# A change to a kernel

A Trainium2 kernel in raw Bass. Each change is traced through the code before it is run; then its result is given, and at the end why.

## The inputs

From the reference program:

~~~python
kernel_name = 'mk_decoder_preln_d1_seqx_r4_96f840'
~~~

The reference program's inputs, by name, type and shape:

~~~text
x: float32 [4, 512, 512]
itok_BxS_13_99985: int32 [4, 512]
ctx_2048: float32 [4, 512, 512]
L0_attn_Wr: float32 [512, 512]
L0_attn_br: float32 [512]
L0_attn_Wk: float32 [512, 512]
L0_attn_bk: float32 [512]
L0_attn_Wv: float32 [512, 512]
L0_attn_bv: float32 [512]
L0_attn_Wg: float32 [512, 512]
L0_attn_bg: float32 [512]
L0_attn_Wo: float32 [512, 512]
L0_attn_bo: float32 [512]
L0_attn_ln_g: float32 [512]
L0_attn_ln_b: float32 [512]
L0_attn_maa_k: float32 [512]
L0_attn_maa_v: float32 [512]
L0_attn_maa_r: float32 [512]
L0_attn_maa_g: float32 [512]
L0_attn_time_decay: float32 [32]
L0_attn_time_faaaa: float32 [32]
L0_ffn_w_fc: float32 [2048, 512]
L0_ffn_w_proj: float32 [512, 2048]
~~~

## The kernel

This version passes the check below. Parts that the changes do not touch are left out, as marked.

~~~python
import math
from contextlib import ExitStack
import numpy as np
import concourse.bass as bass
from concourse import mybir
F32 = mybir.dt.float32
F32R = mybir.dt.float32r
I32 = mybir.dt.int32
I8 = mybir.dt.int8
U32 = mybir.dt.uint32
ALU = mybir.AluOpType
ACT = mybir.ActivationFunctionType
X = mybir.AxisListType.X
ds = bass.ds
P = 128
B, T, C = 4, 512, 512
H, N = 32, 16
Q = 64
NCH = T // Q
G = C // P
TT = T // P
NT = B * TT
E = 4
# ... lines 24 to 32 left out
SHRINKS = np.linspace(0.4, 1.0, 16).astype(np.float32)[10:]
NS = len(SHRINKS)
# ... lines 35 to 40 stand in the diff
    pass
def bc(ap, *shape):
    return ap.to_broadcast([P, *shape])
def allocate(nc, ctx):
    k = Shared()
    def sb(name, shape, dt=F32):
        return ctx.enter_context(nc.sbuf_tensor(name, [P, *shape], dt))
# ... lines 48 to 57 left out
    k.W = [ctx.enter_context(nc.psum_tensor(f"work{i}", [P, 512], F32)) for i in range(4)]
    k.A = [ctx.enter_context(nc.psum_tensor(f"scores{i}", [P, 512], F32)) for i in range(4)]
    def dram(name, shape, dt=F32):
        return nc.dram_tensor(name, shape, dt).ap()
    k.rkvg = dram("rkvg", [4, B, G, P, T])
# ... lines 63 to 65 left out
    k.fc_deq = dram("fc_deq", [HID, C])
    k.proj_deq = dram("proj_deq", [C, HID])
    return k
def allocate_time_mix(nc, ctx, k):
    def sb(name, shape, dt=F32):
        return ctx.enter_context(nc.sbuf_tensor(name, [P, *shape], dt))
    k.wb = sb("wb", [G, Q])
    k.wkv = sb("wkv", [H, N])
# ... lines 74 to 79 stand in the diff
    def __init__(self, nc, ctx):
        def sem(kind):
            return ctx.enter_context(nc.semaphore("q_" + kind))
        self.w_loaded0, self.w_loaded1, self.stored, self.consts = sem("w_loaded0"), sem("w_loaded1"), sem("stored"), sem("consts")
        self.base_step, self.scaled, self.a_ready, self.t_ready = sem("base_step"), sem("scaled"), sem("a_ready"), sem("t_ready")
        self.d_ready, self.sq_ready, self.err_ready = sem("d_ready"), sem("sq_ready"), sem("err_ready")
# ... lines 86 to 98 stand in the diff
        self.d = [sb(f"d{i}", [qb, BLK]) for i in range(2)]
        if y_of is None:
            self.y = sb("y", [qb, BLK])
        self.err, self.cand = sb("err", [NS, qb]), sb("cand", [NS, qb])
        self.base = [sb(f"base{i}", [qb]) for i in range(2)]
        self.rbase = [sb(f"rbase{i}", [qb]) for i in range(2)]
        self.amax, self.least, self.pick = sb("amax", [qb]), sb("least", [qb]), sb("pick", [qb])
        self.scale, self.rscale = sb("scale", [qb]), sb("rscale", [qb])
    def signals(self, s):
        self.w_loaded0, self.w_loaded1, self.stored, self.consts = s.w_loaded0, s.w_loaded1, s.stored, s.consts
# ... lines 109 to 113 left out
    def magnitudes(self, j):
# ... lines 115 to 128 left out
    def store(self, sp, dst, n):
        sp.wait_ge(self.deq_ready, n + 1 + self.DEQ)
        sp.dma_start(dst, self.out(n).rearrange("p b e -> p (b e)")).then_inc(self.stored, 16)
# ... lines 132 to 169 left out
    def round_clip(self, dve, n):
        v = self.nc.vector
        dve.wait_ge(self.y_ready, n + 1 + self.Y)
        v.tensor_scalar(self.out(n), self.out(n), float(QMAX), -float(QMAX), ALU.min, ALU.max).then_inc(self.rounded, 1)
        dve.wait_ge(self.rounded, 2 * n + 1)
        v.tensor_scalar(self.out(n), self.out(n), MAGIC, MAGIC, ALU.add, ALU.subtract).then_inc(self.rounded, 1)
# ... lines 176 to 192 left out
    def to_base(self, pool, n, j):
# ... lines 194 to 196 left out
        self.nc.gpsimd.tensor_tensor(self.magnitudes(j), self.w[j][:], bc(self.rbase[j][:].unsqueeze(2), self.blocks, BLK), ALU.mult).then_inc(self.scaled, 1)
    def to_grid(self, pool, n, j):
        pool.wait_ge(self.pick_step, 6 * n + 6 + self.PICK)
        if self.y_of is None:
            pool.wait_ge(self.stored, 16 * n + self.STORED)
        self.nc.gpsimd.tensor_tensor(self.out(n), self.w[j][:], bc(self.rscale[:].unsqueeze(2), self.blocks, BLK), ALU.mult).then_inc(self.y_ready, 1)
    def from_grid(self, pool, n):
        pool.wait_ge(self.rounded, 2 * n + 2)
        self.nc.gpsimd.tensor_tensor(self.out(n), self.out(n), bc(self.scale[:].unsqueeze(2), self.blocks, BLK), ALU.mult).then_inc(self.deq_ready, 1)
PROJ_NEXT = [("q_base", 2), ("ln",), ("tr",), ("xt",), ("xx",), ("mix", 4), ("mix", 5), ("q_mag", 2)]
PROJ_FIRST = [("ln",), ("tr",), ("xt",), ("xx",), ("weights",), ("mix", 4), ("mix", 5), ("q_base", 2), ("q_mag", 2)]
PROJ_STEPS = [
    ("proj", 0), ("q_shrink", 0, 0), ("mix", 2), ("q_shrink", 0, 1), ("evac", 0, 0), ("q_shrink", 0, 2), ("proj", 1), ("mix", 3),
    ("evac", 0, 1), ("q_shrink", 0, 3), ("ln",), ("evac", 1, 0), ("q_shrink", 0, 4),
    ("evac", 1, 1), ("q_shrink", 0, 5), ("tr",), ("proj", 2), ("xt",), ("q_base", 1), ("q_pick", 0), ("q_grid", 0),
    ("q_mag", 1), ("xx",), ("mix", 4), ("q_round", 0), ("q_shrink", 1, 0), ("evac", 2, 0), ("q_deq", 0), ("proj", 3),
    ("q_shrink", 1, 1), ("evac", 2, 1), ("q_shrink", 1, 2), ("mix", 5), ("evac", 3, 0), ("q_shrink", 1, 3),
# ... lines 214 to 229 stand in the diff
        head_of, lam_of = sb("head_of", [8]), sb("lam_of", [G, 8])
        tok = sb("tok", [P], I32, p=NT)
# ... lines 232 to 234 left out
        onehot, prefix, slot_e = sb("onehot", [E, NT]), sb("prefix", [E, NT]), sb("slot_e", [E, NT])
        ones16 = sb("ones16", [NT])
        counts = sb("counts", [2, E])
# ... lines 238 to 273 stand in the diff
                sp.wait_ge(xT_filled, 4 * b + 4)
                sp.dma_start(xt[:], x_v[ds(b, 1)].rearrange("o p t c -> p (o t) c")).then_inc(x_loaded, 16)
            def load_w(i):
                sp.dma_start(w_nat[i][:], weights[i].rearrange("(g p) i -> p g i", p=P)).then_inc(w_in[i], 16)
            def load_tile(b, j):
                q.load(sp, w_v[ds(2 * b + j, 1)].rearrange("o p x -> p (o x)"), 2 * b + j, j)
            def zero_rows(b):
                sp.dma_start(sorted_v[ds(b, 1)].rearrange("o p t d -> p (o t) d"),
                             zeros[:].unsqueeze(1).to_broadcast([P, SLOT_TILES // B, C])).then_inc(zeroed, 16)
            def store(b, m):
# ... lines 284 to 290 stand in the diff
                store(b, 0)
                store(b, 1)
                if more:
                    load_tile(b + 1, 0)
# ... lines 295 to 304 stand in the diff
                load_w(i)
            load_tile(0, 0)
# ... lines 307 to 309 left out
            sp.wait_ge(zeros_ready, 1)
# ... lines 311 to 319 stand in the diff
        def _(pool):
# ... lines 321 to 355 left out
            g.memset(xT[:, :, 0:1], 0.0).then_inc(xT_zero, 1)
# ... lines 357 to 364 stand in the diff
                        q.to_base(pool, 2 * b + arg[0], arg[0] % 2)
                    elif step == "q_grid":
                        q.to_grid(pool, 2 * b + arg[0], arg[0])
                    elif step == "q_deq":
# ... lines 369 to 374 left out
        def _(act):
            s = nc.scalar
            def weight_copies(lo, hi):
                for u in range(lo, hi):
                    w, ic = divmod(u, G)
                    dst = wo if w == 4 else wt[w]
                    act.wait_ge(wt_filled, u + 1)
                    s.activation(dst[:, ic, :], k.W[u % 4][:], ACT.Copy).then_inc(wt_done, 1)
            def steps(b, script):
                for step, *arg in script:
# ... lines 385 to 388 left out
                    elif step == "ln":
                        act.wait_ge(stat_step, 9 * b + 9 + 9)
                        s.activation(std[:], mv[:, :, 1], ACT.Sqrt, bias=k.eps[:, 0:1]).then_inc(std_ready, 1)
                    elif step == "xt":
                        for ic in range(G):
                            act.wait_ge(xT_filled, 4 * b + 4 + ic + 1 + 4)
                            act.wait_ge(mixed, 16 * b + 16 + 16)
# ... lines 396 to 407 stand in the diff
            act.dma_start(lam_all[:], a["time_decay"].partition_broadcast(P)).then_inc(heads_in, 16)
            act.dma_start(u_all[:], a["time_faaaa"].partition_broadcast(P)).then_inc(heads_in, 16)
            act.sem_inc(proj_filled, 16)
            act.sem_inc(proj_done, 8)
# ... lines 412 to 422 left out
                s.activation(k.wm[:, hp, :], dpos[:], ACT.Exp, scale=lam_pair[:, hp:hp + 1]).then_inc(tables, 1)
# ... lines 424 to 430 stand in the diff
            done = [0]
# ... lines 432 to 536 left out
        def _(pe):
            t = nc.tensor
            def weight_transposes(lo, hi):
                for u in range(lo, hi):
                    w, ic = divmod(u, G)
                    if ic == 0:
                        pe.wait_ge(w_in[w], 16)
                    if u >= 4:
                        pe.wait_ge(wt_done, u - 3)
                    for oc in range(G):
                        if w == 2:
                            m = t.matmul(k.W[u % 4][:, P * oc:P * oc + P], w_nat[w][:, oc, P * ic:P * ic + P],
                                         centre[:], start=True, stop=True)
                        else:
                            m = t.transpose(k.W[u % 4][:, P * oc:P * oc + P], w_nat[w][:, oc, P * ic:P * ic + P], k.ident[:])
                    m.then_inc(wt_filled, 1)
            def steps(b, script):
                for step, *arg in script:
                    if step == "tr":
                        pe.wait_ge(xn_ready, 4 * b + 4 + 4)
                        for ic in range(G):
                            if not (isinstance(b, int) and b < 0):
                                pe.wait_ge(proj_done, 16 * b + 4 + ic + 1 + 8)
                            for tt in range(TT):
                                m = t.transpose(k.A[ic][:, P * tt:P * tt + P], xt[:, tt, P * ic:P * ic + P], k.ident[:])
                            m.then_inc(xT_filled, 1)
                    elif step == "weights":
# ... lines 564 to 569 stand in the diff
                        banks = (k.W, k.A)[m % 2]
                        for oc in range(G):
                            pe.wait_ge(proj_done, 16 * b + 4 * m - 8 + oc + 1 + 8)
                            if m == 3 and not (isinstance(b, int) and b == B - 1):
                                pe.wait_ge(xT_ready, 4 * b + 4 + oc + 1)
# ... lines 575 to 577 left out
                            mm.then_inc(proj_filled, 1)
            pe.sem_inc(xT_filled, 4)
            pe.wait_ge(const_step, N_CONST)
            pe.wait_ge(eid_ready, 1)
            t.transpose(k.W[2][:, 0:NT], eid_row[:], k.ident[0:NT, 0:NT]).then_inc(small_mm, 1)
            pe.wait_ge(vecs_in, 16 * 10)
            t.transpose(k.W[3][:, 0:10 * G], vecs[:], k.ident[0:10 * G, 0:10 * G]).then_inc(small_mm, 1)
            pe.wait_ge(tot_ready, 1)
            t.matmul(k.W[1][:, 0:E], tri[:], tiles[:], start=True, stop=True).then_inc(small_mm, 1)
            t.matmul(k.W[1][:, E:2 * E], ones[:], tiles[:], start=True, stop=True).then_inc(small_mm, 1)
            pe.wait_ge(cols_ready, 1)
            t.matmul(k.W[0][:, 0:G], centre[:], k.cols[:, BV, :], start=True, stop=True).then_inc(small_mm, 1)
            steps(-1, PROJ_FIRST)
            pe.wait_ge(wt_done, WO)
# ... lines 592 to 600 stand in the diff
        ahead = word.endswith("+")
        name = word.rstrip("+")
        kind = name.rstrip("0123456789_")
# ... lines 604 to 614 stand in the diff
    sqr1_1 ysq2 kbd1+ vbd1+ pos1_3 sqr1_2 ysq3 turn0 grstd2 turn1 pos1_4 turn2 grstd3 turn3 mag0+ sqr1_3 turn4 sqr1_4 pos1_5
    vn0+ kbd2+ sqr1_5 pos0_0+ pos0_1+ uT0+ sqr0_0+ vn1+ pos0_2+ sqr0_1+ kbd3+ pos0_3+ vbd2+ pos0_4+ rstd turn5 turn6 turn7
# ... lines 617 to 623 stand in the diff
    err0_5+ zn0+ gated0+ sums0_4+ kn3+ sums0_5+ attm3_0+ pick0+
""")
PE_ORDER = order("""
    sc3 vT3 var1 u3 y2 kT0+ y3 turn0 var2 sc0+ var3 turn1 turn2 turn3 turn4 vT0+ sc1+ wo0 u0+ vT1+ wo1 wo2 kT1+ wo3 turn5
# ... lines 628 to 638 stand in the diff
            return ctx.enter_context(nc.semaphore("at_" + name))
        rkv, gate = two("u_rkv", [3, T]), two("u_gate", [T])
        rw = two("rw", [T])
        def part(zone, i, n):
            return zone[:, n * i:n * i + n]
        rm = [part(zone_hi, i, 4 * T).rearrange("p (j c t) -> p j c t", j=4, c=NCH) for i in range(2)]
        attm = [part(zone_hi, 2 + i, 4 * T).rearrange("p (c j t) -> p c j t", c=NCH, j=4) for i in range(2)]
        kbd = [part(zone_lo, i, 2 * T).rearrange("p (c a t) -> p c a t", c=NCH, a=2) for i in range(2)]
# ... lines 647 to 659 stand in the diff
        kn_filled, kn_ready, vn_filled, vn_ready = sem("kn_filled"), sem("kn_ready"), sem("vn_filled"), sem("vn_ready")
        u_filled, u_ready, scanned = sem("u_filled"), sem("u_ready"), sem("scanned")
        y_filled, yc_ready, sq_ready, var_filled, gvar_ln, grstd = sem("y_filled"), sem("yc_ready"), sem("sq_ready"), sem("var_filled"), sem("gvar_ln"), sem("grstd")
        zn_ready, gated = sem("zn_ready"), sem("gated")
        wo_filled, x_loaded, xb_ready, x1_ready, x1_stored = sem("wo_filled"), sem("x_loaded"), sem("xb_ready"), sem("x1_ready"), sem("x1_stored")
        stat_step, var_ln, rstd_ready, h_ready, slots_now = sem("stat_step"), sem("var_ln"), sem("rstd_ready"), sem("h_ready"), sem("slots_now")
        turned, at_hi_ready, at_lo_ready = sem("turned"), sem("at_hi_ready"), sem("at_lo_ready")
        rows_left = sem("rows_left")
        x_v = a["x"].rearrange("b (t p) c -> b p t c", p=P)
        x1_v = k.x1.rearrange("(b t p) c -> b p t c", b=B, p=P)
# ... lines 670 to 676 stand in the diff
        def at_place(t, u):
# ... lines 678 to 682 left out
        def bank_of(kind, g, x=0):
            return k.W[ring[(kind, g, x)] % 4]
        def program(eng, script, step):
            for kind, i, ahead in script:
                if ahead:
                    step(-1, 0, kind, i)
            with eng.Fori(0, B - 1) as b:
                for kind, i, ahead in script:
                    step(b, b + 1 if ahead else b, kind, i)
# ... lines 692 to 722 stand in the diff
                    done(sp, x1_stored, 16 * b)
                    sp.sem_inc(passed, 1)
                    sp.dma_start(xb[:], x_v[ds(b, 1)].rearrange("o p t c -> p (o t) c")).then_inc(x_loaded, 16)
                elif kind == "st_x":
                    done(sp, x1_ready, 4 * b + 4)
# ... lines 728 to 734 stand in the diff
                sp.dma_start(raw(4 * i, 4), fc_v[i]).then_inc(fc_in[i], 16)
            done(sp, x1_stored, 16 * B)
            sp.wait_ge(q.stored, 16 * 4 * B + q.STORED)
        @block.gpsimd
        def _(pool):
            g_ = nc.gpsimd
            def step(body, b, kind, i):
                g = i[0] if i else 0
                U, p = 4 * b + g, g % 2
                n = N0 + 2 * b + g
                if kind == "rw":
                    pool.wait_ge(loaded[p], 48 * (2 * b + g // 2 + 1))
                    done(pool, y_filled, U - 1)
                    g_.tensor_tensor(rw[p][:].rearrange("p (c t) -> p c t", t=Q), rkv[p][:, 0, :].rearrange("p (c t) -> p c t", t=Q),
                                     bc(k.wb[:, g:g + 1, :], NCH, Q), ALU.mult).then_inc(rw_ready, 1)
                elif kind == "tobase":
                    q.to_base(pool, n, i[0])
                elif kind == "grid":
                    q.to_grid(pool, n, i[0])
                elif kind == "deq":
                    q.from_grid(pool, n)
                elif kind == "xbias":
                    pool.wait_ge(x_loaded, 16 * b + 16)
                    g_.tensor_tensor(xb[:], xb[:], k.bo[:].unsqueeze(1).to_broadcast([P, TT, C]), ALU.add).then_inc(xb_ready, 1)
                elif kind == "scat":
                    g_.tensor_copy(slot_now[:], k.slot[:, ds(4 * b, 4)]).then_inc(slots_now, 1)
                    pool.wait_ge(slots_now, 5 * b + 1)
                    for t in range(TT):
                        done(pool, h_ready, 4 * b + t + 1)
                        if t:
                            pool.wait_ge(slots_now, 5 * b + t + 1)
# ... lines 766 to 771 stand in the diff
            pool.sem_inc(rows_left, EARLIER)
            pool.sem_inc(rw_ready, EARLIER)
            program(pool, POOL_ORDER, step)
        @block.scalar
        def _(act):
            s = nc.scalar
            for x in (kbd_ready, vbd_ready, vn_ready, u_ready, yc_ready, sq_ready, gvar_ln, grstd):
                act.sem_inc(x, EARLIER)
            s.preload_act_table_set("natural_log_exp_and_others")
            def step(body, b, kind, i):
# ... lines 782 to 784 left out
                if kind == "turn":
                    if last(body):
# ... lines 787 to 789 left out
                        s.activation(at_place(at_hi, u), four(k.A[u % 4]), ACT.Copy).then_inc(at_hi_ready, 1)
# ... lines 791 to 820 left out
                elif kind == "ysq":
                    done(act, y_filled, U + 1)
                    done(act, gated, U - 1)
                    s.activation(yc[p][:], bank_of("y", g)[:], ACT.Copy).then_inc(yc_ready, 1)
                    done(act, var_filled, U)
                    s.activation(sq[:], bank_of("y", g)[:], ACT.Square).then_inc(sq_ready, 1)
                elif kind == "grstd":
                    done(act, var_filled, U + 1)
                    done(act, zn_ready, U)
                    s.activation(grstd_t[:], bank_of("var", g)[:], ACT.Ln, bias=k.eps[:, 1:2]).then_inc(gvar_ln, 1)
                    done(act, gvar_ln, U + 1)
                    s.activation(grstd_t[:], grstd_t[:], ACT.Exp, scale=-0.5).then_inc(grstd, 1)
                elif kind == "rstd":
                    act.wait_ge(stat_step, 9 * b + 9)
                    s.activation(ln_var[:], mv[:, :, 1], ACT.Ln, bias=k.eps[:, 0:1]).then_inc(var_ln, 1)
                    act.wait_ge(var_ln, b + 1)
                    done(act, h_ready, 4 * b)
                    s.activation(rstd[:], ln_var[:], ACT.Exp, scale=-0.5).then_inc(rstd_ready, 1)
            program(act, ACT_ORDER, step)
# ... lines 840 to 847 stand in the diff
                g = i[0] if i else 0
                U, p = 4 * b + g, g % 2
                n = N0 + 2 * b + g
                if kind == "turn":
                    if last(body):
                        u = i[0]
# ... lines 854 to 859 stand in the diff
                    q.difference(dve, n, g, i[1])
# ... lines 861 to 901 left out
                    v.tensor_tensor(xb[:, t, :], bank_of("wo", 0, t)[:], xb[:, t, :], ALU.add).then_inc(x1_ready, 1)
# ... lines 903 to 917 left out
        def _(pe):
# ... lines 919 to 925 left out
            def bank(body, kind, g, x=0):
                at = ring[(kind, g, x)]
# ... lines 928 to 940 left out
            def step(body, b, kind, i):
# ... lines 942 to 991 left out
                elif kind == "var":
                    w = bank(body, "var", g)
                    done(pe, sq_ready, U + 1)
                    t_.matmul(w[:], k.j16[:], sq[:], start=True, stop=True).then_inc(var_filled, 1)
                elif kind == "turn":
                    if last(body):
                        u = i[0]
                        pe.wait_ge(raw_in, 16 * E)
# ... lines 1000 to 1006 left out
                elif kind == "wo":
                    t = i[0]
                    done(pe, gated, 4 * b + 4)
                    w = bank(body, "wo", 0, t)
                    tok = slice(P * t, P * t + P)
# ... lines 1012 to 1017 stand in the diff
    for kind, i, ahead in PE_ORDER:
        if kind in ("kT", "vT"):
            uses += [({"kT": "kn", "vT": "vn"}[kind], i[0], x, ahead) for x in range(2)]
        elif kind in ("u", "y", "var"):
            uses.append((kind, i[0], 0, ahead))
        elif kind == "wo":
            uses.append((kind, 0, i[0], ahead))
    assert len(uses) % 4 == 0
    return uses
# ... lines 1027 to 1033 stand in the diff
""")
SEARCH_ACT = order("""
    gap mag pos0 gap pos1 gap sqr0 pos2 gap sqr1 pos3 gap sqr2 pos4 gap sqr3 pos5 gap sqr4 gap sqr5
""")
def search_steps(script, gap):
    out = []
    for n in reversed(range(B)):
        at = SEARCH_PERIOD * n
        for kind, i, _ in script:
# ... lines 1043 to 1047 left out
def experts(nc, k, at_hi, at_lo, fc_hi, fc_lo, raw, raw_t, w_proj, signals, fc_in, pj_in, scattered):
    ctx = ExitStack()
    with ctx:
        def two(name, shape, dt=F32):
            return [ctx.enter_context(nc.sbuf_tensor(f"{name}{i}", [P, *shape], dt)) for i in range(2)]
        def sem(name):
            return ctx.enter_context(nc.semaphore("ex_" + name))
        N0 = 4 * B
        hn, gu, yo = two("ex_h", [C]), two("ex_gu", [C]), two("ex_y", [C])
        hh, hl, gh, gl = two("ex_hT_hi", [4, P], F32R), two("ex_hT_lo", [4, P], F32R), two("ex_guT_hi", [4, P], F32R), two("ex_guT_lo", [4, P], F32R)
        loaded, stored = [sem(f"loaded{i}") for i in range(2)], [sem(f"stored{i}") for i in range(2)]
        fc_filled, fc_hi_ready, fc_lo_ready = sem("fc_filled"), sem("fc_hi_ready"), sem("fc_lo_ready")
# ... lines 1060 to 1066 stand in the diff
        early_banks = [k.A[3], k.A[2], k.A[1], k.A[0], k.W[3], k.W[2]]
        h_v = k.h_sorted.rearrange("(t p) d -> t p d", p=P)
# ... lines 1069 to 1077 left out
        block = ctx.enter_context(nc.Block())
        @block.sync
        def _(sp):
# ... lines 1081 to 1084 left out
            sp.wait_ge(scattered, 64 * B)
# ... lines 1086 to 1109 left out
        def _(pool):
# ... lines 1111 to 1118 left out
        def _(pe):
# ... lines 1120 to 1172 left out
        def _(act):
# ... lines 1174 to 1185 left out
            def search(gap):
# ... lines 1187 to 1218 left out
        def _(dve):
# ... lines 1220 to 1228 left out
            def search(gap):
# ... lines 1230 to 1257 left out
FT = FB // P
NBLK = B * T // FB
LAG = 2
def ffn(nc, k, out, fc_hi, fc_lo, pj_hi, pj_lo, raw_t, raw_at, pj_in):
    ctx = ExitStack()
    with ctx:
        def sb(name, shape, dt=F32):
            return ctx.enter_context(nc.sbuf_tensor("ff_" + name, [P, *shape], dt))
        def sem(name):
            return ctx.enter_context(nc.semaphore("ff_" + name))
        xs = [sb(f"x{i}", [FT, C]) for i in range(2)]
        yg = sb("y", [FT, C])
        place = [raw_at]
        def late(name, shape, dt=F32):
            at = place[0]
# ... lines 1273 to 1278 left out
        stats, mv, std, rstd, pause = sb("stats", [FT, 6]), sb("mv", [FT, 2]), sb("std", [FT]), sb("rstd", [FT]), sb("pause", [1])
        x_in, x_out, y_in = [sem(f"x_in{i}") for i in range(2)], [sem(f"x_out{i}") for i in range(2)], sem("y_in")
# ... lines 1281 to 1294 left out
        block = ctx.enter_context(nc.Block())
        @block.sync
        def _(sp):
# ... lines 1298 to 1309 left out
        def _(pool):
# ... lines 1311 to 1318 left out
        def _(act):
# ... lines 1320 to 1354 left out
        def _(dve):
# ... lines 1356 to 1419 left out
        def _(pe):
# ... lines 1421 to 1428 left out
            def proj(g):
# ... lines 1430 to 1481 left out
def decoder_block(nc, a, out):
    with ExitStack() as ctx:
        k = allocate(nc, ctx)
# ... lines 1485 to 1508 stand in the diff
                experts(nc, k, at_hi, at_lo, fc_hi, fc_lo, raw, raw_t, a["w_proj"], signals, fc_in, pj_in, scattered)
            pj_hi, pj_lo = (part.enter_context(nc.sbuf_tensor(n, [P, HC, C], F32R)) for n in ("pj_hi", "pj_lo"))
            ffn(nc, k, out, fc_hi, fc_lo, pj_hi, pj_lo, raw_t, raw_at, pj_in)
_NAMES = {"x": "x", "tok": "itok_BxS_13_99985", "ctx": "ctx_2048", "w_fc": "L0_ffn_w_fc", "w_proj": "L0_ffn_w_proj"}
# ... lines 1513 to 1528 left out
~~~

## The check

Each version is built for the chip and then run in the instruction-level simulator with its race detector on. The run must end, and the outputs must be finite and agree with the reference within bounds. A version can fail by a data race, a semaphore race, a deadlock, NaN or inf, wrong values, a read of memory that it has not written, or a refusal by the build. The simulator fills memory that was never written with NaN and refuses most reads of bytes that still belong to an earlier tile.

## Change 1, to the kernel above

~~~diff
--- before.py
+++ after.py
@@ -35,6 +35,7 @@
 QW = 1024
 ROW_AT = 640
 ROW_EX = HID - 2 * ROW_AT
+RAW_BYTES = 16 * 512 * 4
 TINY = 1e-8
 BIG_LAM = 1e30
 class Shared:
@@ -74,6 +75,14 @@
     k.wm = sb("wm", [H // 2, Q])
     k.scan_w = sb("scan_w", [G, 32, NCH - 1])
     k.bo = sb("bo_rows", [C])
+class Area:
+    def __init__(self, nc, at, size):
+        self.nc, self.at, self.end = nc, at, at + size
+    def place(self, name, shape, dt=F32, p=P):
+        t = self.nc.alloc_sbuf_tensor_at(name, [p, *shape], dt, offset=self.at)
+        self.at += -(-math.prod(shape) * (1 if dt == I8 else 4) // 32) * 32
+        assert self.at <= self.end, name
+        return t
 VEC_NAMES = ["br", "bk", "bv", "bg", "ln_g", "ln_b", "maa_r", "maa_k", "maa_v", "maa_g"]
 BR, BK, BV, BG, LNG, LNB, MAA = 0, 1, 2, 3, 4, 5, 6
 class QuantSignals:
@@ -86,13 +95,13 @@
         self.pick_step, self.y_ready, self.rounded, self.deq_ready = sem("pick_step"), sem("y_ready"), sem("rounded"), sem("deq_ready")
 class Quant:
     D, ERR, Y, DEQ, PICK, STORED = 2, 2, 2, 1, 12, 16
-    def __init__(self, nc, ctx, k, signals, name, width, magnitudes=2, y_of=None):
+    def __init__(self, nc, place, k, signals, name, width, magnitudes=2, y_of=None):
         self.signals(signals)
         self.nc, self.shrink, self.top, self.off = nc, k.shrink, k.top, k.off
         self.blocks = qb = width // BLK
         self.y_of = y_of
         def sb(kind, shape, dt=F32):
-            return ctx.enter_context(nc.sbuf_tensor(f"{name}_{kind}", [P, *shape], dt))
+            return place(f"{name}_{kind}", shape, dt)
         self.w = [sb(f"w{i}", [qb, BLK]) for i in range(2)]
         self.a = [sb(f"a{i}", [qb, BLK]) for i in range(magnitudes)]
         self.t = [sb(f"t{i}", [qb, BLK], I8) for i in range(2)]
@@ -214,16 +223,33 @@
     ("evac", 3, 1), ("q_shrink", 1, 4), ("q_base", 2), ("q_shrink", 1, 5), ("q_mag", 2), ("q_pick", 1),
     ("q_grid", 1), ("q_round", 1), ("q_deq", 1),
 ]
-PROJ_LAST = [x for x in PROJ_STEPS if x not in PROJ_NEXT]
-def front(nc, k, q, a, wt, wo):
-    ctx = ExitStack()
-    with ctx:
-        def sb(name, shape, dt=F32, p=P):
-            return ctx.enter_context(nc.sbuf_tensor(name, [p, *shape], dt))
+PROJ_LAST = [x for x in PROJ_STEPS if x not in PROJ_NEXT and x not in (("q_round", 1), ("q_deq", 1))]
+PROJ_LAST.insert(PROJ_LAST.index(("evac", 1, 1)) + 1, ("wo",))
+LAST_TILE = 2 * B - 1
+WT_BYTES, X_BYTES, SETUP_BYTES, KEEP_BYTES = 4 * G * C * 4, 24608, 22016, 10752
+TM_BYTES = WT_BYTES + X_BYTES + SETUP_BYTES + KEEP_BYTES
+def front(nc, ctx, block, k, q, a, wo, zone_at, tm_at, first_loads, proj_done, mixed, out_stored, blocks, blank, wt_done):
+    if True:
         def sem(name):
             return ctx.enter_context(nc.semaphore(name))
+        zone = Area(nc, zone_at, 2 * RAW_BYTES)
+        projected = Area(nc, tm_at, WT_BYTES)
+        rows = Area(nc, tm_at + WT_BYTES, X_BYTES)
+        setup = Area(nc, tm_at + WT_BYTES + X_BYTES, SETUP_BYTES)
+        keep = Area(nc, tm_at + WT_BYTES + X_BYTES + SETUP_BYTES, KEEP_BYTES)
+        sb = setup.place
         weights = [a["Wr"], a["Wk"], a["Wv"], a["Wg"], a["Wo"]]
-        w_nat = [sb(f"w_nat{i}", [G, C]) for i in range(5)]
+        wt = [projected.place(f"wt{m}", [G, C]) for m in range(4)]
+        w_nat, xm = [None] * 5, [None] * 4
+        for i in (2, 3):
+            w_nat[i] = zone.place(f"w_nat{i}", [G, C])
+        for i in (2, 3):
+            xm[i] = zone.place(f"xm{i}", [G, T])
+        for i in (0, 1):
+            w_nat[i] = zone.place(f"w_nat{i}", [G, C])
+        for i in (0, 1):
+            xm[i] = zone.place(f"xm{i}", [G, T])
+        w_nat[4] = sb("w_nat4", [G, C])
         vecs = sb("vecs", [P], p=10 * G)
         lam_all, u_all = sb("lam_all", [H]), sb("u_all", [H])
         lam_ch, lam_pair, u_pair = sb("lam_ch", [G]), sb("lam_pair", [H // 2]), sb("u_pair", [H // 2])
@@ -238,36 +264,31 @@
         over, tiles = sb("over", [E, NT]), sb("tiles", [E])
         first, off = sb("first", [E]), sb("off", [E])
         slot_f, exp_c, exp_f = sb("slot_f", [NT]), sb("exp_c", [SLOT_TILES, E - 1]), sb("exp_f", [SLOT_TILES])
-        centre, tri, ones, zeros = sb("centre", [P]), sb("tri", [P]), sb("ones", [P]), sb("zeros", [C])
+        centre, tri, ones, zeros = sb("centre", [P]), sb("tri", [P]), sb("ones", [P]), keep.place("zeros", [C])
         t_row, diff, rev = sb("t_row", [Q]), sb("diff", [Q]), sb("rev", [1])
         k128, tile_no = sb("k128", [NT]), sb("tile_no", [SLOT_TILES])
         dpos, dgt, deq0 = sb("dpos", [Q]), sb("dgt", [Q]), sb("deq0", [Q])
         not_first = sb("not_first", [32, NCH - 1])
         w_q, wkv_h, diag_u = sb("w_q", [G]), sb("wkv_h", [H]), sb("diag_u", [H // 2, Q])
-        xt = sb("x_in", [TT, C])
-        stats, mv, std, rstd = sb("stats", [TT, 6]), sb("mv", [TT, 2]), sb("std", [TT]), sb("rstd", [TT])
-        pause = sb("pause", [1])
-        xT = sb("xT", [G, T + 1])
-        xx = sb("xx", [G, T])
-        xm = [sb(f"xm{i}", [G, T]) for i in range(4)]
-        out = [sb(f"proj_out{i}", [T]) for i in range(2)]
+        xt, xT, xx = rows.place("x_in", [TT, C]), rows.place("xT", [G, T + 1]), rows.place("xx", [G, T])
+        out = [keep.place(f"proj_out{i}", [T]) for i in range(G)]
+        stats, mv, std, rstd = (keep.place(n, s) for n, s in (("stats", [TT, 6]), ("mv", [TT, 2]), ("std", [TT]), ("rstd", [TT])))
+        pause = keep.place("pause", [1])
         vecs_in, heads_in, routed_in, bo_in = sem("vecs_in"), sem("heads_in"), sem("routed_in"), sem("bo_in")
         w_in = [sem(f"w_in{i}") for i in range(5)]
         zeros_ready, zeroed, const_step, dve_step = sem("zeros_ready"), sem("zeroed"), sem("const_step"), sem("dve_step")
-        wt_filled, wt_done = sem("wt_filled"), sem("wt_done")
+        wt_filled = sem("wt_filled")
         small_mm, lam_exp, tables, lam_ready, eid_ready = sem("small_mm"), sem("lam_exp"), sem("tables"), sem("lam_ready"), sem("eid_ready")
         cols_ready, tot_ready, small_read = sem("cols_ready"), sem("tot_ready"), sem("small_read")
         x_loaded, stat_step, std_ready, rstd_ready, xn_ready = sem("x_loaded"), sem("stat_step"), sem("std_ready"), sem("rstd_ready"), sem("xn_ready")
         xT_filled, xT_ready, xx_ready, xT_zero = sem("xT_filled"), sem("xT_ready"), sem("xx_ready"), sem("xT_zero")
-        mixed, proj_filled, proj_done = sem("mixed"), sem("proj_filled"), sem("proj_done")
-        out_stored = [sem(f"out_stored{i}") for i in range(2)]
+        proj_filled = sem("proj_filled")
         x_v = a["x"].rearrange("b (t p) c -> b p t c", p=P)
         w_v = a["w_fc"].rearrange("(n p r) i -> n p (r i)", p=P, r=2)
         deq_v = k.fc_deq.rearrange("(n p r) i -> n p (r i)", p=P, r=2)
         sorted_v = k.h_sorted.rearrange("(n t p) d -> n p t d", n=B, p=P)
         N_CONST = 21
         WO = 4 * G
-        block = ctx.enter_context(nc.Block())
         @block.sync
         def _(sp):
             def load_x(b):
@@ -284,7 +305,7 @@
                 for oc in range(G):
                     sp.wait_ge(proj_done, 16 * b + 4 * m + oc + 1 + 8)
                     dst = k.rkvg[m, ds(b, 1), oc].rearrange("o p t -> p (o t)")
-                    sp.dma_start(dst, out[oc % 2][:]).then_inc(out_stored[oc % 2], 16)
+                    sp.dma_start(dst, out[oc][:]).then_inc(out_stored[oc], 16)
             def batch(b, more):
                 if more:
                     load_x(b + 1)
@@ -295,10 +316,12 @@
                 store(b, 2)
                 zero_rows(b)
                 q.store(sp, deq_v[ds(2 * b, 1)].rearrange("o p x -> p (o x)"), 2 * b)
+                if not more:
+                    first_loads(sp)
                 store(b, 3)
                 if more:
                     load_tile(b + 1, 1)
-                q.store(sp, deq_v[ds(2 * b + 1, 1)].rearrange("o p x -> p (o x)"), 2 * b + 1)
+                    q.store(sp, deq_v[ds(2 * b + 1, 1)].rearrange("o p x -> p (o x)"), 2 * b + 1)
             sp.dma_start(tok[:], a["tok"].rearrange("b (i p) -> (b i) p", p=P)).then_inc(routed_in, 16)
             load_x(0)
             for i in range(4):
@@ -311,9 +334,8 @@
             with sp.Fori(0, B - 1) as b:
                 batch(b, True)
             batch(B - 1, False)
-            for i in range(2):
-                sp.wait_ge(out_stored[i], 16 * (8 * B + 1))
-            sp.wait_ge(q.stored, 16 * 2 * B + q.STORED)
+            for i in range(G):
+                sp.wait_ge(out_stored[i], 16 * (4 * B + 1))
             sp.wait_ge(bo_in, 16)
             sp.wait_ge(zeroed, 16 * B)
         @block.gpsimd
@@ -357,8 +379,11 @@
             q.constants(pool)
             q.init(pool)
             g.memset(zeros[:], 0.0).then_inc(zeros_ready, 1)
-            for i in range(2):
+            for i in range(G):
                 pool.sem_inc(out_stored[i], 16)
+            pool.wait_ge(wt_done, WO)
+            for x in blocks:
+                g.memset(x[:], 0.0).then_inc(blank, 1)
             def steps(b, script):
                 for step, *arg in script:
                     if step == "q_base":
@@ -396,12 +421,14 @@
                             s.activation(xT[:, ic, 1:T + 1], k.A[ic][:], ACT.Copy).then_inc(xT_ready, 1)
                     elif step == "weights":
                         weight_copies(0, WO)
+                    elif step == "wo":
+                        weight_copies(WO, 5 * G)
                     elif step == "evac":
                         m, half = arg
                         for oc in (2 * half, 2 * half + 1):
                             act.wait_ge(proj_filled, 16 * b + 4 * m + oc + 1 + 16)
-                            act.wait_ge(out_stored[oc % 2], 16 * (8 * b + 2 * m + oc // 2 + 1))
-                            s.activation(out[oc % 2][:], (k.W, k.A)[m % 2][oc][:], ACT.Silu if m == 3 else ACT.Identity,
+                            act.wait_ge(out_stored[oc], 16 * (4 * b + m + 1))
+                            s.activation(out[oc][:], (k.W, k.A)[m % 2][oc][:], ACT.Silu if m == 3 else ACT.Identity,
                                          bias=k.bv_c[:, oc:oc + 1] if m == 2 else k.cols[:, m, oc:oc + 1]).then_inc(proj_done, 1)
             for i, name in enumerate(VEC_NAMES):
                 act.dma_start(vecs[G * i:G * i + G, :], a[name].rearrange("(g p) -> g p", p=P)).then_inc(vecs_in, 16)
@@ -424,7 +451,6 @@
             with act.Fori(0, B - 1) as b:
                 steps(b, PROJ_STEPS)
             steps(B - 1, PROJ_LAST)
-            weight_copies(WO, 5 * G)
         @block.vector
         def _(dve):
             v = nc.vector
@@ -564,6 +590,11 @@
                         pe.wait_ge(cols_ready, 1)
                         pe.wait_ge(small_read, 1)
                         weight_transposes(0, WO)
+                    elif step == "wo":
+                        for i in range(G):
+                            pe.wait_ge(proj_done, 16 * b + i + 1 + 8)
+                        weight_transposes(WO, 5 * G)
+                        pe.wait_ge(wt_done, 5 * G)
                     elif step == "proj":
                         m = arg[0]
                         pe.wait_ge(mixed, 16 * b + 4 * m + 4 + 16)
@@ -592,9 +623,6 @@
             with pe.Fori(0, B - 1) as b:
                 steps(b, PROJ_STEPS)
             steps(B - 1, PROJ_LAST)
-            for i in range(G):
-                pe.wait_ge(proj_done, 16 * (B - 1) + 8 + i + 1 + 8)
-            weight_transposes(WO, 5 * G)
 def order(text):
     steps = []
     for word in text.split():
@@ -604,11 +632,11 @@
         steps.append((kind, [int(x) for x in name[len(kind):].split("_") if x], int(ahead)))
     return steps
 SP_ORDER = order("""
-    ld_rm3 ld_rkv0+ ld_x ld_rkv1+ ld_c ld_rm0+ ld_g2 ld_t0+ ld_g3 ld_rm1+ ld_rkv2+ st_t0 ld_g0+ ld_g1+ ld_rkv3+ ld_rm2+
+    ld_rm3 ld_rkv0+ ld_x ld_rkv1+ ld_c ld_rm0+ ld_g2 ld_t0+ tail+ ld_g3 ld_rm1+ ld_rkv2+ st_t0 ld_g0+ ld_g1+ ld_rkv3+ ld_rm2+
     ld_t1+ st_x st_t1
 """)
 POOL_ORDER = order("""
-    rw0+ tobase0+ rw1+ grid1 deq1 rw2+ tobase1+ scat left rw3+ xbias+ grid0+ deq0+
+    rw0+ tail+ tobase0+ rw1+ grid1 deq1 rw2+ tobase1+ scat left rw3+ xbias+ grid0+ deq0+
 """)
 ACT_ORDER = order("""
     uT1 pos0_5 sqr0_3 vn2 mag1 vbd3 uT2 kbd0+ grstd0 sqr0_4 vbd0+ pos1_0 sqr0_5 pos1_1 ysq1 vn3 uT3 grstd1 sqr1_0 pos1_2
@@ -617,7 +645,7 @@
     turn8 turn9 turn10 turn11 turn12 turn13 turn14 turn15 sqr0_2+ ysq0+
 """)
 DVE_ORDER = order("""
-    err1_0 attm3_1 scan3 err1_1 sums1_0 zn1 err1_2 round0 gated1 base0+ sums1_1 kn0+ sums1_2 attm0_0+ zn2 err1_3 attm0_1+
+    err1_0 attm3_1 scan3 err1_1 sums1_0 zn1 err1_2 round0 gated1 base0+ sums1_1 kn0+ tail+ sums1_2 attm0_0+ zn2 err1_3 attm0_1+
     gated2 zn3 gated3 turn0 err1_4 turn1 attm1_0+ sums1_3 turn2 sums1_4 turn3 err1_5 turn4 res0 sums1_5 err0_0+ err0_1+
     scan0+ pick1 sums0_0+ res1 res2 round1 kn1+ sums0_1+ res3 err0_2+ err0_3+ moments kn2+ base1+ sums0_2+ attm1_1+ h turn5
     turn6 turn7 turn8 turn9 turn10 turn11 turn12 turn13 turn14 turn15 attm2_0+ scan1+ attm2_1+ err0_4+ sums0_3+ scan2+
@@ -628,11 +656,16 @@
     turn6 turn7 turn8 turn9 turn10 turn11 turn12 turn13 turn14 turn15 kT2+ u1+ y0+ vT2+ sc2+ u2+ var0+ kT3+ y1+
 """)
 EARLIER = 64
-def attention(nc, k, q, a, wo, raw, raw_in, zone_hi, zone_lo, at_hi, at_lo, fc_in, scattered):
+def time_mix(nc, k, signals, a, wo, raw, raw_at, raw_in, zone_hi, zone_lo, zone_at, tm_at, at_hi, at_lo, fc_in, scattered):
     ctx = ExitStack()
     with ctx:
-        def sb(name, shape, dt=F32):
-            return ctx.enter_context(nc.sbuf_tensor(name, [P, *shape], dt))
+        late = Area(nc, tm_at, WT_BYTES)
+        search = Area(nc, tm_at + WT_BYTES, X_BYTES)
+        early = Area(nc, tm_at + WT_BYTES + X_BYTES, SETUP_BYTES)
+        small = Area(nc, tm_at + TM_BYTES - 288, 288)
+        q_front = Quant(nc, Area(nc, raw_at, RAW_BYTES).place, k, signals, "q", QW)
+        q = Quant(nc, search.place, k, signals, "p", ROW_AT)
+        sb = early.place
         def two(name, shape, dt=F32):
             return [sb(f"{name}{i}", shape, dt) for i in range(2)]
         def sem(name):
@@ -647,13 +680,12 @@
         vbd = [part(zone_lo, 2 + i, 2 * T).rearrange("p (c a t) -> p c a t", c=NCH, a=2) for i in range(2)]
         kn = [part(zone_lo, 4 + i, 2 * T).rearrange("p (c n) -> p c n", c=NCH) for i in range(2)]
         vn = [part(zone_lo, 6 + i, 2 * T).rearrange("p (c n) -> p c n", c=NCH) for i in range(2)]
-        uT, ssc = sb("uT", [32, NCH - 1]), two("ssc", [32, NCH - 1])
-        yc, sq, grstd_t = two("yc", [T]), sb("sq", [T]), sb("grstd_t", [T])
-        yg = sb("yg", [G, T])
-        xb, h = sb("xb", [TT, C]), sb("h_rows", [TT, C])
-        stats, mv, ln_var, rstd = sb("stats2", [TT, 6]), sb("mv2", [TT, 2]), sb("ln_var2", [TT]), sb("rstd2", [TT])
-        slot_now = sb("slot_now", [TT], U32)
-        pause, pause_p = sb("pause2", [1]), sb("pause_p", [1])
+        uT, *ssc = (search.place(n, [32, NCH - 1]) for n in ("uT", "ssc0", "ssc1"))
+        *yc, sq, grstd_t = (late.place(n, [T]) for n in ("yc0", "yc1", "sq", "grstd_t"))
+        yg, xb, h = (late.place(n, [TT, C]) for n in ("yg", "xb", "h_rows"))
+        stats, mv, ln_var, rstd = (small.place(n, s) for n, s in (("stats2", [TT, 6]), ("mv2", [TT, 2]), ("ln_var2", [TT]), ("rstd2", [TT])))
+        slot_now = small.place("slot_now", [TT], U32)
+        pause, pause_p = small.place("pause2", [1]), small.place("pause_p", [1])
         loaded, gate_in = [sem(f"loaded{i}") for i in range(2)], [sem(f"gate_in{i}") for i in range(2)]
         rm_loaded, blank, passed = [sem(f"rm_loaded{i}") for i in range(2)], sem("blank"), sem("passed")
         kbd_ready, vbd_ready, rw_ready, scores_filled, attm_ready = sem("kbd_ready"), sem("vbd_ready"), sem("rw_ready"), sem("scores_filled"), sem("attm_ready")
@@ -670,7 +702,10 @@
         w_v = a["w_proj"].rearrange("(i p) x -> i p x", p=P)
         deq_v = k.proj_deq.rearrange("(i p) x -> i p x", p=P)
         fc_v = k.fc_deq.rearrange("(i u p) d -> i p u d", u=4, p=P)
+        fc_rows = k.fc_deq.rearrange("(n p r) i -> n p (r i)", p=P, r=2)
         N0 = 2 * B
+        proj_done, mixed, wt_done = sem("proj_done"), sem("mixed"), sem("wt_done")
+        out_stored = [sem(f"out_stored{i}") for i in range(G)]
         block = ctx.enter_context(nc.Block())
         def last(body):
             return isinstance(body, int) and body == B - 1
@@ -692,31 +727,53 @@
             for kind, i, ahead in script:
                 if not ahead:
                     step(B - 1, B - 1, kind, i)
+        def load_unit(sp, b, g):
+            for m in (1, 2, 0):
+                sp.dma_start(rkv[g % 2][:, m, :], k.rkvg[m, ds(b, 1), g].rearrange("o p t -> p (o t)")).then_inc(loaded[g % 2], 16)
+        def load_blocks(sp, b, g):
+            for j in range(4):
+                sp.dma_start(rm[g % 2][32 * j:32 * j + 32, j].rearrange("p c t -> p (c t)"),
+                             k.rkvg[0, ds(b, 1), g, 32 * j:32 * j + 32].rearrange("o p t -> p (o t)")).then_inc(rm_loaded[g % 2], 16)
+        def load_gate(sp, b, g):
+            sp.dma_start(gate[g % 2][:], k.rkvg[3, ds(b, 1), g].rearrange("o p t -> p (o t)")).then_inc(gate_in[g % 2], 16)
+        def first_loads(sp):
+            for i in range(G):
+                sp.wait_ge(out_stored[i], 16 * (4 + 1))
+            load_unit(sp, 0, 0)
+            load_unit(sp, 0, 1)
+            sp.wait_ge(blank, 2)
+            for g in range(2):
+                load_blocks(sp, 0, g)
+                load_gate(sp, 0, g)
+        front(nc, ctx, block, k, q_front, a, wo, zone_at, tm_at, first_loads, proj_done, mixed, out_stored, rm, blank, wt_done)
         @block.sync
         def _(sp):
-            def step(_, b, kind, i):
+            def step(body, b, kind, i):
                 g = i[0] if i else 0
                 U, p = 4 * b + g, g % 2
+                if isinstance(body, int) and body < 0 and kind in ("ld_rkv", "ld_rm", "ld_g") and g < 2:
+                    return
                 if kind == "ld_rkv":
                     done(sp, kbd_ready, 2 * U - 2)
                     done(sp, vbd_ready, 2 * U - 2)
                     sp.sem_inc(passed, 1)
                     done(sp, rw_ready, U - 1)
-                    for m in (1, 2, 0):
-                        sp.dma_start(rkv[p][:, m, :], k.rkvg[m, ds(b, 1), g].rearrange("o p t -> p (o t)")).then_inc(loaded[p], 16)
+                    load_unit(sp, b, g)
                 elif kind == "ld_rm":
                     done(sp, scores_filled, 4 * U - 4)
-                    for j in range(4):
-                        sp.dma_start(rm[p][32 * j:32 * j + 32, j].rearrange("p c t -> p (c t)"),
-                                     k.rkvg[0, ds(b, 1), g, 32 * j:32 * j + 32].rearrange("o p t -> p (o t)")).then_inc(rm_loaded[p], 16)
+                    load_blocks(sp, b, g)
                 elif kind == "ld_g":
                     done(sp, gated, U - 1)
-                    sp.dma_start(gate[p][:], k.rkvg[3, ds(b, 1), g].rearrange("o p t -> p (o t)")).then_inc(gate_in[p], 16)
+                    load_gate(sp, b, g)
                 elif kind == "ld_t":
                     q.load(sp, w_v[ds(b, 1), :, ROW_AT * g:ROW_AT * g + ROW_AT].rearrange("o p x -> p (o x)"), N0 + 2 * b + g, g)
+                elif kind == "tail":
+                    if isinstance(body, int) and body < 0:
+                        q_front.store(sp, fc_rows[LAST_TILE], LAST_TILE)
                 elif kind == "st_t":
                     q.store(sp, deq_v[ds(b, 1), :, ROW_AT * g:ROW_AT * g + ROW_AT].rearrange("o p x -> p (o x)"), N0 + 2 * b + g)
                 elif kind == "ld_c":
+                    sp.wait_ge(q.stored, 16 * N0 + q.STORED)
                     sp.dma_start(raw(4 * b, 4), a["ctx"][ds(b, 1)].rearrange("o (f p) d -> p (o f) d", p=P)).then_inc(raw_in, 16)
                 elif kind == "ld_x":
                     done(sp, h_ready, 4 * b)
@@ -728,7 +785,8 @@
                     sp.sem_inc(passed, 1)
                     sp.dma_start(x1_v[ds(b, 1)].rearrange("o p t c -> p (o t) c"), xb[:]).then_inc(x1_stored, 16)
             sp.sem_inc(x1_stored, EARLIER)
-            sp.wait_ge(blank, 2)
+            sp.wait_ge(mixed, 16 * B + 16)
+            sp.wait_ge(proj_done, 16 * B + 8)
             program(sp, SP_ORDER, step)
             for i in range(4):
                 sp.wait_ge(turned, 4 * i + 4)
@@ -766,6 +824,9 @@
                         g_.tensor_tensor(pause_p[:], k.eps[:, 0:1], k.eps[:, 0:1], ALU.mult).then_inc(slots_now, 1)
                         g_.indirect_dma_start(k.h_sorted[:, :], bass.IndirectOffsetOnAxis(slot_now[:, t:t + 1], 0),
                                               h[:, t, :], None).then_inc(scattered, 16)
+                elif kind == "tail":
+                    if isinstance(body, int) and body < 0:
+                        q_front.from_grid(pool, LAST_TILE)
                 elif kind == "left" and not last(body):
                     pool.wait_ge(scattered, 64 * b + 64)
                     pool.sem_inc(rows_left, 1)
@@ -840,8 +901,6 @@
         @block.vector
         def _(dve):
             v = nc.vector
-            for x in rm:
-                v.memset(x[:], 0.0).then_inc(blank, 1)
             for x in (kn_ready, attm_ready, scanned, zn_ready, gated, x1_ready, h_ready):
                 dve.sem_inc(x, EARLIER)
             def step(body, b, kind, i):
@@ -854,6 +913,9 @@
                         done(dve, y_filled, 4 * B)
                         dve.wait_ge(at_hi_ready, u + 1)
                         v.tensor_tensor(at_place(at_lo, u), four(k.A[u % 4]), at_place(at_hi, u).bitcast(F32), ALU.subtract).then_inc(at_lo_ready, 1)
+                elif kind == "tail":
+                    if isinstance(body, int) and body < 0:
+                        q_front.round_clip(dve, LAST_TILE)
                 elif kind == "base":
                     q.base_scale(dve, n, g, B + b + 1)
                 elif kind == "err":
@@ -1012,6 +1074,7 @@
                     for g in range(G):
                         m = t_.matmul(w[:], yg[:, g, tok], wo[:, g, :], start=(g == 0), stop=(g == G - 1))
                     m.then_inc(wo_filled, 1)
+            pe.wait_ge(proj_done, 16 * B + 8)
             program(pe, PE_ORDER, step)
 def work_bank_uses():
     uses = []
@@ -1027,7 +1090,6 @@
 bank_uses = work_bank_uses()
 ring = {u[:3]: i for i, u in enumerate(bank_uses)}
 USED_TILES = NT + E - 1
-RAW_BYTES = 16 * 512 * 4
 SEARCH_PERIOD = 8
 SEARCH_DVE = order("""
     base0 gap gap err0 gap err1 gap sums0 err2 gap sums1 err3 gap sums2 err4 gap sums3 err5 gap sums4 gap sums5 pick gap gap round
@@ -1060,7 +1122,9 @@
         hT_filled, hT_hi, hT_lo, p_filled, silu_ready, gu_ready = sem("hT_filled"), sem("hT_hi"), sem("hT_lo"), sem("p_filled"), sem("silu_ready"), sem("gu_ready")
         guT_filled, guT_hi, guT_lo, y_filled, y_ready = sem("guT_filled"), sem("guT_hi"), sem("guT_lo"), sem("y_filled"), sem("y_ready")
         hT_bank, p_bank, guT_bank, y_bank, fc_bank = k.W[0:2], k.W[2:4], k.A[0:2], k.A[2], k.A[3]
-        q = Quant(nc, ctx, k, signals, "e", ROW_EX, 1,
+        def sb(name, shape, dt=F32):
+            return ctx.enter_context(nc.sbuf_tensor(name, [P, *shape], dt))
+        q = Quant(nc, sb, k, signals, "e", ROW_EX, 1,
                   lambda n: raw_t[:, 4 * (n - N0):4 * (n - N0) + 4].rearrange("p u x -> p (u x)")[:, 2 * ROW_AT:].rearrange("p (b e) -> p b e", e=BLK))
         w_v = w_proj.rearrange("(i p) x -> i p x", p=P)
         EARLY = 6
@@ -1485,24 +1549,21 @@
         raw_in = ctx.enter_context(nc.semaphore("raw_in"))
         fc_in, pj_in = ([ctx.enter_context(nc.semaphore(f"{n}{i}")) for i in range(4)] for n in ("fc_in", "pj_in"))
         scattered = ctx.enter_context(nc.semaphore("scattered"))
+        raw_t = ctx.enter_context(nc.sbuf_tensor("raw", [P, 16, 512], F32, side="right"))
+        raw_at = nc.sbuf_top
+        zone = ExitStack()
+        zone_hi, zone_lo = (zone.enter_context(nc.sbuf_tensor(n, [P, 16 * 512], F32, side="right")) for n in ("zone_hi", "zone_lo"))
+        zone_at = nc.sbuf_top
+        at_hi, at_lo = (nc.alloc_sbuf_tensor_at(n, [P, 4 * E, 512], F32R, offset=raw_at - (i + 1) * RAW_BYTES)
+                        for i, n in enumerate(("at_hi", "at_lo")))
+        signals = QuantSignals(nc, ctx)
+        def raw(n, count):
+            return raw_t[:, n:n + count] if isinstance(n, int) else raw_t[:, ds(n, count)]
         with ExitStack() as part:
-            signals = QuantSignals(nc, ctx)
             allocate_time_mix(nc, part, k)
             wo = part.enter_context(nc.sbuf_tensor("wo", [P, G, C], F32))
-            with ExitStack() as proj:
-                q = Quant(nc, proj, k, signals, "q", QW)
-                wt = [proj.enter_context(nc.sbuf_tensor(f"wt{m}", [P, G, C], F32)) for m in range(4)]
-                front(nc, k, q, a, wt, wo)
-            raw_t = ctx.enter_context(nc.sbuf_tensor("raw", [P, 16, 512], F32, side="right"))
-            raw_at = nc.sbuf_top
-            zone = ExitStack()
-            zone_hi, zone_lo = (zone.enter_context(nc.sbuf_tensor(n, [P, 16 * 512], F32, side="right")) for n in ("zone_hi", "zone_lo"))
-            at_hi, at_lo = (nc.alloc_sbuf_tensor_at(n, [P, 4 * E, 512], F32R, offset=raw_at - (i + 1) * RAW_BYTES)
-                            for i, n in enumerate(("at_hi", "at_lo")))
-            def raw(n, count):
-                return raw_t[:, n:n + count] if isinstance(n, int) else raw_t[:, ds(n, count)]
-            q = Quant(nc, part, k, signals, "p", ROW_AT)
-            attention(nc, k, q, a, wo, raw, raw_in, zone_hi, zone_lo, at_hi, at_lo, fc_in, scattered)
+            part.enter_context(nc.sbuf_tensor("time_mix_area", [P, TM_BYTES // 4], F32, side="right"))
+            time_mix(nc, k, signals, a, wo, raw, raw_at, raw_in, zone_hi, zone_lo, zone_at, nc.sbuf_top, at_hi, at_lo, fc_in, scattered)
         with ExitStack() as part:
             fc_hi, fc_lo = (part.enter_context(nc.sbuf_tensor(n, [P, 4, HID], F32R)) for n in ("fc_hi", "fc_lo"))
             with zone:
~~~

### Trace

1. The hunks, in order.
- `RAW_BYTES` moves up; class `Area` places tensors at fixed offsets, rounded to 32 bytes; `Quant` allocates through `place`.
- `PROJ_LAST` loses `q_round 1` and `q_deq 1` and gains `wo` after `evac 1,1`; `front` shares the attention block.
- `w_nat0` to `w_nat3` and `xm` go into the zone; `wt`, `xt/xT/xx`, setup tiles (with `w_nat4`) and `keep` into the time-mix area; `out` and `out_stored` go from 2 to 4.
- SP: `first_loads` in batch 3, the store of tile 7 and the `q.stored` wait removed.
- Pool zeroes `rm` after `wt_done`; ACT and PE get a `wo` step.
- `tail+` on SP, pool, DVE; areas `late`, `search`, `early`, `small` alias the front's.
- SP skips six prologue loads; new waits on `mixed`, `proj_done`, `q.stored`; the DVE memset goes.
- `experts` gets `sb`; `raw` and the zones are allocated earlier.

2. Do the area asserts hold? `rows`: 8192 + 8224 (8208 rounded) + 8192 = 24608, exact. `keep`: 2048 + 8192 + 96 + 4×32 = 10464, and `small` starts at 10752 − 288 = 10464, holding 96 + 6×32 = 288. `late`: 4×2048 + 3×8192 = 32768. `early`: 12288 + 4096 + 4096 = 20480 of 22016. The printed setup tiles come to about 19584 of 22016; lines 232 to 234 are left out. `q_front` takes 30720 in large tiles, leaving 2048 for 2 tiles of 24·qb and 9 of 4·qb bytes: qb = 16 gives 1344 and fits, qb = 32 gives 2688 and does not. `BLK` is left out, so this stays open.

3. SBUF total. Right side: 32768 + 65536 + 90144 = 188448. Left: `wo` 8192, `wb` 1024, `wkv` 2048, `wm` 4096, `scan_w` 3584, `bo` 2048 = 20992. Sum 209440. The Trainium skill, "SBUF — State Buffer", gives about 208 KiB usable, so about 3,400 bytes remain for lines 48 to 57, which are left out.

4. `out_stored[oc]`. Pool adds 16; each store adds 16. `evac` waits `16 * (4 * b + m + 1)`: (0,0) needs 16, the seed; (0,1) 32, one store done; (2,1) 160, nine stores; (3,3) 256, fifteen. The final wait is 272, sixteen stores. A slot's next store needs the evac that waited on the previous one, so one DMA is in flight per semaphore. `first_loads` waits 80: the four stores of batch 0 per `oc`, which cover the `rkvg` rows it reads.

5. The `wo` step, b = 3. PE order is proj 0, proj 1, wo, proj 2, proj 3. It waits `proj_done` 57 to 60, the evacs of m = 0 out of `k.W`, then transposes u = 16..19 into `k.W[0..3]`. ACT copies each after `wt_filled` u + 1, following `evac 1,1`. Could proj 2 overwrite a bank under the copy? `pe.wait_ge(wt_done, 5 * G)` stands in between. The removed wait on m = 2 is replaced by this one, and ACT's earlier steps need only proj 0 and 1.

6. Pool's `wait_ge(wt_done, WO)` precedes its steps: a cycle? The printed pool steps are quantiser steps; in `PROJ_FIRST`, `weights` comes before `q_base 2` and `q_mag 2`, and pool's constants and `zeros` come before the wait. Nothing printed makes the 16 copies depend on later pool work.

7. Zone aliasing. `zone_at` is the start of `zone_lo`: `w_nat2` = `kbd`, `w_nat3` = `vbd`, `xm2` = `kn`, `xm3` = `vn`; `zone_hi`: `w_nat0/1` = `rm`, `xm0/1` = `attm`. The `rm` memsets follow `wt_done` 16, so PE has read `w_nat0/1`; the memset writes all of `rm` under the name `zone_hi`, GpSimd to SBUF, a legal operand. `sp.wait_ge(blank, 2)` precedes `load_blocks`. `kn`, `vn`, `attm` are filled from PE results, and PE starts only after `proj_done` 72, the last evac of m = 3; their writer lines are left out.

8. `early` over `setup`, the earliest new overwrite in the time-mix area. `rkv[0]` and part of `rkv[1]` cover `w_nat4` (bytes 0 to 8192), read by PE in `wo`. `first_loads` follows `store(3, 2)`, which waits `proj_done` 65 to 68; those evacs follow proj 2, which follows the wait for `wt_done` 20. Ordered. The other setup tiles: PE reads `centre`, `tri`, `vecs` before `PROJ_FIRST` ends; ACT reaches SP through `proj_done`, DVE through `mixed`, pool through `deq_ready` in the store of tile 6. Their reader lines are mostly left out. Pool's `rw0` write waits `loaded[0]` 48 and inherits the chain.

9. `search` over `rows`, `late` over `wt`. SP waits `mixed` 80, equal to proj (3,3)'s `48 + 12 + 4 + 16`, the last mix, and `proj_done` 72 before `ld_t0` writes `q.w[0]` or `ld_x` writes `xb`. `yc` and `sq` wait `y_filled`, `grstd_t` waits `var_filled`, both from PE after its 72. No write lands before PE has finished with `wt`.

10. Tile 7's tail. Pool's `q_grid 1` stays in the front, so `y_ready` reaches 10. DVE prologue: base0, kn0, tail: `rounded` 15, 16, before `round0` (17, 18). Pool: rw0, tail waits 16, `deq_ready` reaches 9, then tobase0. SP: ld_t0, then tail waits `7 + 1 + 1` = 9; `stored` reaches 144. `grid0` (n = 8) waits 128 + 16 = 144, met. A cycle? base0 needs `ld_t0`, issued before SP's tail; kn0 needs PE's kT0, first in its prologue, and ACT's kbd0 stands ahead of mag0, which is the step behind tobase0. The chain runs through.

11. `raw` holds `q_front`. `ld_c` waits `stored` 144: tile 7's store follows its pick, grid, round and deq, so the area is idle. The same SP wait orders the last `fc_deq` write before the final `fc_v` loads, covering the removed wait.

12. What the removed block boundary covered. Later `rkvg` loads follow `out_stored` 272 on SP. `zeroed` 64 and `bo_in` are still waited by SP before `ld_x`; `xbias` waits `x_loaded`, and `scat` waits `h_ready`, downstream of `xb`. The skipped loads are issued in `first_loads` with the same counts: `loaded` 48, `rm_loaded` 64, `gate_in` 16 per parity. Two `sem_inc(passed, 1)` are dropped; no printed line waits on `passed`. How the builder treats two sections per engine in one block, the Trainium skill does not say.

13. Weighing. No printed line gives a race, a cycle or a count mismatch. The riskiest new access is `load_unit` onto `w_nat4`, closed by `pe.wait_ge(wt_done, 5 * G)` and the `proj_done` wait in `store(3, 2)`. Open points lie in unseen lines: `BLK`, the SBUF margin of about 3,400 bytes, and setup readers. The version is expected to pass; a build refusal or a race on an aliased area is the remaining risk.

Verdict before the run: it passes the check (chance of passing: 66 in 100).

### Result

The version passed the check. It also gave the right result on a Trainium2 chip.

## Why change 1 passed

A near version read memory that it had not written, or went out of bounds:

~~~text
RuntimeError: Attempt to read data for sbuf tensor zone_hi (id: 19) accessed memory that's potentially conflicting with
  - w_nat0_123 (line 82, 
~~~

From that version to this one:

~~~diff
--- before.py
+++ after.py
@@ -229,5 +229,5 @@
 WT_BYTES, X_BYTES, SETUP_BYTES, KEEP_BYTES = 4 * G * C * 4, 24608, 22016, 10752
 TM_BYTES = WT_BYTES + X_BYTES + SETUP_BYTES + KEEP_BYTES
-def front(nc, ctx, block, k, q, a, wo, zone_at, tm_at, first_loads, proj_done, mixed, out_stored, blank, wt_done):
+def front(nc, ctx, block, k, q, a, wo, zone_at, tm_at, first_loads, proj_done, mixed, out_stored, blocks, blank, wt_done):
     if True:
         def sem(name):
@@ -383,6 +383,6 @@
                 pool.sem_inc(out_stored[i], 16)
             pool.wait_ge(wt_done, WO)
-            for i in range(2):
-                g.memset(w_nat[i][:], 0.0).then_inc(blank, 1)
+            for x in blocks:
+                g.memset(x[:], 0.0).then_inc(blank, 1)
             def steps(b, script):
                 for step, *arg in script:
@@ -746,5 +746,5 @@
                 load_blocks(sp, 0, g)
                 load_gate(sp, 0, g)
-        front(nc, ctx, block, k, q_front, a, wo, zone_at, tm_at, first_loads, proj_done, mixed, out_stored, blank, wt_done)
+        front(nc, ctx, block, k, q_front, a, wo, zone_at, tm_at, first_loads, proj_done, mixed, out_stored, rm, blank, wt_done)
         @block.sync
         def _(sp):
~~~

The easiest place to break is the zeroing of `rm`, which the change moves from DVE to pool while the same bytes first serve as `w_nat0` and `w_nat1`. `zone` places `w_nat2`, `w_nat3`, `xm2`, `xm3` (4 × 8192 = 32768 bytes) over `zone_lo`; the next 16384 bytes, `w_nat0/1`, are `rm[0]` and `rm[1]` in `zone_hi`, each 4·T floats.

`load_blocks` writes only `rm[g % 2][32 * j:32 * j + 32, j]`, one quarter of each tile. The other three quarters get their value under the name `zone_hi` only from `for x in blocks: g.memset(x[:], 0.0)`, with `rm` passed as `blocks`. `pool.wait_ge(wt_done, WO)` puts it after the transposes that read the weights, and `sp.wait_ge(blank, 2)` puts the loads after it.

The near version had `g.memset(w_nat[i][:], 0.0)`: same addresses, same waits, other name. The off-diagonal bytes stayed with `w_nat0`, and the message refuses a read of `zone_hi` as conflicting with `w_nat0_123`. The reader is likely the score matmul, whose lines are left out. The deciding rule is the simulator's, from the message: for most reads, bytes must have been last written under the name that reads them. The near version would likely have held the same zeros on a chip (not run).

The trace in hindsight. The forecast was right. Step 7 decided it: it mapped `w_nat0/1` onto `rm`, noted that the memset writes all of `rm` under the name `zone_hi`, and tied it to `wt_done` 16 and `blank` 2.

The result settles the open doubts: `q_front` fits `RAW_BYTES` (step 2), SBUF suffices (step 3), and two sections per engine in one block build (step 12). Steps 2, 3, 7 (writers of `kn`, `vn`, `attm`), 8 (setup readers), 10 (what `base0` and `kn0` wait on) and 12 (`passed`, `h_ready`) rested on left-out lines.

To carry over. When a change places two SBUF tensors on the same bytes and the later one is only partly filled by DMA, check that the fill of the remainder is written through the name that will be read, after the last reader of the earlier name.
